# A change to a kernel

A Trainium2 kernel in raw Bass for eight cores. Each change is traced through the code before it is run; then its result is given, and at the end why.

## The inputs

The reference program's inputs, by name, type and shape, before any split over the cores:

~~~text
L0_attn_hidden_states: float32 [1, 1024, 256]
L0_attn_W_qkvz: float32 [256, 12288]
L0_attn_W_ba: float32 [256, 64]
L0_attn_conv_w: float32 [8192, 4]
L0_attn_dt_bias: float32 [32]
L0_attn_A_log: float32 [32]
L0_attn_norm_weight: float32 [128]
L0_attn_W_out: float32 [4096, 256]
L0_ffn_w_router: float32 [256, 16]
L0_ffn_we1: float32 [16, 256, 128]
L0_ffn_we3: float32 [16, 256, 128]
L0_ffn_we2: float32 [16, 128, 256]
L0_ffn_ws1: float32 [256, 512]
L0_ffn_ws3: float32 [256, 512]
L0_ffn_ws2: float32 [512, 256]
L0_c: float32 [1, 256]
L0_wmod: float32 [256, 1536]
~~~

## The kernel

This version passes the check below. Parts that the changes do not touch are left out, as marked.

~~~python
import numpy as np
import concourse.bass as bass
from concourse import mybir
from contextlib import ExitStack
F32 = mybir.dt.float32
F32R = mybir.dt.float32r
ALU = mybir.AluOpType
ACT = mybir.ActivationFunctionType
AX = mybir.AxisListType
CORES = 8
T, D = 1024, 256
C = 128
NC = T // C
OWN = NC - 1
KT = D // 128
NP = 16
NH = 2 * NP
PW = 768
QCOL, KCOL, VCOL, ZCOL = 0, 128, 256, 512
TAPS = 4
QT = C + TAPS - 1
NE, NS, TOPK = 16, 4, 4
NT = NE + NS
HB = 64
BB = 16
QB = 2 * BB
NB = C // BB
UG = 8
NU = 2 * NC
SLOTS = 100
PE_SLOTS = {
    "gate_rows": (-218,), "decays_turned": (-24,), "products_turned": (76,), "k": (49, 57), "v0": (67, 71),
    "nk": (95,), "kk": (100, 116), "v1": (121, 133), "qz": (142,), "kq": (160,), "vt": (175, 178, 178, 181),
    "y0": (210, 210), "kt": (204, 239), "u0": (230, 231), "y1": (231, 247), "u1": (245, 254), "z0": (253,),
    "zt": (262,), "t1": (279,), "g": (270, 281, 289, 290), "xo": (298,), "gr": (297, 314, 330, 335, 344, 359, 365),
    "ks": (307, 318, 333, 337, 351, 362, 369), "qs": (375,), "pu": (378,), "ot": (394,), "wo": (436,),
    "k@0": (-7, -1), "v0@0": (38, 92), "nk@0": (98,), "kk@0": (103, 107), "v1@0": (118, 119), "qz@0": (125,),
    "kq@0": (165,), "vt@0": (174, 179, 182, 187), "y0@0": (218, 222), "kt@0": (216, 239), "u0@0": (219, 235),
    "y1@0": (232, 249), "u1@0": (240, 254), "z0@0": (255,), "zt@0": (262,), "t1@0": (278,),
    "g@0": (273, 290, 290, 295), "xo@0": (298,), "gr@0": (296, 315, 328, 334, 343, 360, 365),
    "ks@0": (306, 321, 331, 340, 347, 361, 368), "qs@0": (372,), "pu@0": (377,), "ot@0": (393,), "wo@0": (436,),
    "k@15": (51, 57), "v0@15": (65, 73), "nk@15": (96,), "kk@15": (105, 116), "v1@15": (123, 134), "qz@15": (136,),
    "kq@15": (160,), "vt@15": (172, 180, 182, 183), "y0@15": (211, 216), "kt@15": (204, 233), "u0@15": (221, 230),
    "y1@15": (232, 239), "u1@15": (242, 257), "z0@15": (256,), "zt@15": (264,), "t1@15": (275,),
    "g@15": (275, 282, 285, 291), "xo@15": (312,), "gr@15": (292, 317, 340, 349, 362, 383, 395),
    "ks@15": (303, 319, 346, 357, 364, 384, 398), "qs@15": (417,), "pu@15": (444,), "ot@15": (502,),
    "wo@15": (550,),
}
ACT_SLOTS = {
    "exps": (-18,), "decay": (30,), "round": (32,), "k": (48, 59), "v0": (68, 85), "k_silu": (92,),
    "k_square": (92,), "kk": (104, 105, 113, 117), "v1": (123, 133), "qz": (137,), "q_silu": (145,),
    "v0_silu": (162,), "q_square": (156,), "v1_silu": (176,), "vt": (186, 187, 189, 199),
    "kt": (208, 213, 234, 236), "xf": (228, 244), "y1": (229, 241), "p": (239, 257), "z0": (252,), "zt": (266,),
    "t1": (290,), "g": (284, 299, 299, 301), "xo": (302,), "o1": (388,), "squares": (398,), "ogt": (401,),
    "round@0": (3,), "k@0": (49, 66), "v0@0": (76, 94), "k_silu@0": (100,), "k_square@0": (100,),
    "kk@0": (102, 103, 103, 110), "v1@0": (119, 122), "qz@0": (135,), "q_silu@0": (139,), "v0_silu@0": (147,),
    "q_square@0": (157,), "v1_silu@0": (182,), "vt@0": (187, 191, 192, 193), "kt@0": (213, 213, 232, 235),
    "xf@0": (230, 245), "y1@0": (224, 243), "p@0": (238, 259), "z0@0": (259,), "zt@0": (266,), "t1@0": (287,),
    "g@0": (278, 295, 297, 299), "xo@0": (302,), "o1@0": (387,), "squares@0": (394,), "ogt@0": (398,),
    "round@15": (32,), "k@15": (48, 60), "v0@15": (82, 85), "k_silu@15": (92,), "k_square@15": (92,),
    "kk@15": (105, 106, 111, 120), "v1@15": (122, 128), "qz@15": (136,), "q_silu@15": (145,), "v0_silu@15": (164,),
    "q_square@15": (151,), "v1_silu@15": (168,), "vt@15": (178, 190, 201, 202), "kt@15": (205, 206, 213, 230),
    "xf@15": (211, 256), "y1@15": (227, 244), "p@15": (246, 269), "z0@15": (259,), "zt@15": (270,), "t1@15": (271,),
    "g@15": (289, 290, 290, 311), "xo@15": (320,), "o1@15": (357,), "squares@15": (424,), "ogt@15": (433,),
}
DVE_SLOTS = {
    "gates": (-222,), "residual_gates": (16,), "softplus": (-75, -70, -8), "beta": (-184,), "products": (60,),
    "tables": (117,), "k_conv": (74, 77, 80), "nk": (91, 94, 98), "decays": (83, 83, 86, 101), "wl": (162,),
    "v0_conv": (98, 110, 117), "v1_conv": (130, 138, 160), "q_conv": (136, 141, 144), "kq": (155,),
    "substitute": (145, 154, 164), "turn": (191, 192), "y0": (202, 209), "u0": (213, 215), "turn_again": (214, 217),
    "st": (294, 302, 313, 320, 334, 355, 362), "r": (301, 309, 316, 330, 348, 357, 373), "o1": (381,), "o2": (382,),
    "acc": (424,), "k_conv@0": (66, 66, 81), "nk@0": (99, 102, 103), "decays@0": (83, 98, 104, 105), "wl@0": (153,),
    "v0_conv@0": (97, 113, 126), "v1_conv@0": (123, 133, 143), "q_conv@0": (126, 144, 156), "kq@0": (164,),
    "substitute@0": (156, 159, 171), "turn@0": (199, 206), "y0@0": (208, 213), "u0@0": (210, 224),
    "turn_again@0": (220, 228), "st@0": (293, 307, 312, 318, 335, 355, 363),
    "r@0": (301, 307, 316, 325, 348, 359, 366), "o1@0": (382,), "o2@0": (382,), "acc@0": (422,),
    "k_conv@15": (64, 75, 79), "nk@15": (92, 92, 96), "decays@15": (83, 90, 91, 101), "wl@15": (145,),
    "v0_conv@15": (99, 112, 116), "v1_conv@15": (128, 133, 161), "q_conv@15": (139, 145, 145), "kq@15": (155,),
    "substitute@15": (147, 152, 167), "turn@15": (198, 200), "y0@15": (205, 210), "u0@15": (210, 215),
    "turn_again@15": (213, 248), "st@15": (298, 299, 310, 316, 367, 371, 377),
    "r@15": (298, 300, 315, 351, 367, 371, 385), "o1@15": (421,), "o2@15": (490,), "acc@15": (537,),
}
POOL_SLOTS = {
# ... lines 84 to 87 left out
SP_SLOTS = {
# ... lines 89 to 94 left out
FIRST = ("gate_rows", "decays_turned", "products_turned", "exps", "decay", "gates", "residual_gates", "softplus", "beta",
         "products", "tables")
def order(slots):
    parts = [(n * SLOTS + at, n, i, name, j) for n in range(NP) for i, (name, ats) in enumerate(slots.items())
             if "@" not in name and (n == 0 or name not in FIRST)
             for j, at in enumerate(slots.get(f"{name}@{n}", ats))]
    return [(n, name, j) for _, n, _, name, j in sorted(parts)]
def history(j):
    return [u for u in range(4 * j, 4 * j + 4) if u % NC != OWN]
A_PARTS, I_PARTS = ("k", "v0", "nk", "kk", "v1", "qz", "kq", "vt"), ("y0", "kt", "u0", "y1", "u1", "z0", "zt", "t1", "g", "xo")
A_BANKS, I_BANKS = 2, 3
NORM = 54
C_ID = 0
C_MASK = C_ID + 4 * 128
C_ONE = C_MASK + QB
C_N = C_ONE + 1
class Count:
    def __init__(self, sem, per):
        self.sem, self.per, self.passed = sem, per, {}
    def need(self, eng, n, k):
        value = n * self.per + k
        if value > self.passed.get(eng, 0):
            eng.wait_ge(self.sem, value)
            self.passed[eng] = value
def adaln_block(nc, x, valid, w_qkvz, w_ba, conv_w, dt_bias, a_log, norm_w, w_out, w_router, we1, we3, we2,
                ws1, ws3, ws2, c_in, wmod, consts, d_alpha, d_last, d_blocks, d_inverses, out):
    ctx = ExitStack()
    with ctx:
        def sb(name, shape, dtype=F32):
            return ctx.enter_context(nc.sbuf_tensor(name, shape, dtype))
        def sem(name):
            return ctx.enter_context(nc.semaphore(name))
        def counted(name, per):
            return Count(sem(name), per)
        cst = sb("cst", [128, C_N])
# ... lines 130 to 153 left out
        xd = sb("xd", [128, NU, QB])
        xt = sb("xt", [128, NU, HB])
        xc = sb("xc", [128, NU, QB])
        yc = sb("yc", [128, NU, HB])
        xf = sb("xf", [128, NU, C])
        xo = sb("xo", [128, 2, C])
        gk = [sb(f"gk{i}", [128, NU, C]) for i in range(2)]
        st = sb("st", [128, 2, C])
# ... lines 162 to 175 left out
        shift = sb("shift", [128, KT, NC])
# ... lines 177 to 181 left out
        bank = [ctx.enter_context(nc.psum_tensor(f"bank{i}", [128, 512], F32)) for i in range(8)]
        A_RING, I_RING, STEP, OB = bank[0:2], bank[2:5], bank[5:7], bank[7]
        ident = cst[:, C_ID:C_ID + 128]
        ones = cst[:, C_ONE:C_ONE + 1]
        def bc(ap, shape):
            return ap.broadcast_to(shape)
        flags = {}
        def flag(name):
            if name not in flags:
                flags[name] = sem(name)
            return flags[name]
        steps = {}
        def link(eng, name, ins):
            steps[name] = steps.get(name, 0) + 1
            ins.then_inc(flag(name), 1)
            eng.wait_ge(flag(name), steps[name])
# ... lines 198 to 203 left out
        full = {part: counted(f"{part}_filled", len(PE_SLOTS[part])) for part in A_PARTS + I_PARTS}
# ... lines 205 to 225 left out
        blocks_stored, blocks_in = counted("blocks_in_dram", 16 * NB), counted("blocks_loaded", 16)
        base = counted("substitution_steps", 2 * (BB - 1))
        inverses_stored, xd_in = counted("inverses_in_dram", 16), counted("inverses_placed", 16 * NB)
        turned = counted("blocks_turned", 2)
        yc_ready, xc_added, xt_turned, xf_copied = (counted(w, 2) for w in (
            "level0_product", "level0_added", "level0_turned", "level0_copied"))
        y1_done, p_done = counted("level1_product", 2), counted("level1_added", 2)
        z0_done, zt_done, t1_done = (counted(w, 1) for w in ("first_last_product", "both_last_products", "second_added"))
        g_done, xo_done = counted("g_copied", 4), counted("own_inverse_turned", 1)
        ks_full, r_ready = counted("key_state_full", 2 * OWN), counted("r_ready", 2 * OWN)
        gr_full, st_ready = counted("state_step_full", 2 * OWN), counted("state_ready", 2 * OWN)
        qs_full, pu_full, pu_copied = (counted(w, 1) for w in ("query_state_full", "query_u_full", "query_u_copied"))
# ... lines 238 to 244 left out
        banks, before = {}, {}
# ... lines 246 to 250 left out
        def bank_of(n, part, j):
            return banks[n, part, j]
# ... lines 253 to 278 left out
        def flat(t):
            return t[:, :, :].rearrange("p a b -> p (a b)")
        BAB, MODB, GATEB = bank[4], bank[5], bank[6]
# ... lines 282 to 290 left out
        HE, QE = NE // 2, NE // 4
        def expert(t):
            if t < NE:
                return e_w1[t // QE][:, t % QE], e_w3[t // QE][:, t % QE], e_w2[t // HE][:, t % HE]
            return s_w1[:, t - NE], s_w3[:, t - NE], s_w2[:, t - NE]
# ... lines 296 to 305 left out
        block = ctx.enter_context(nc.Block())
        @block.sync
        def _(sp):
# ... lines 309 to 312 left out
            for i, slot in enumerate((0, 1, 3, 4)):
                sp.dma_start(wmod_sb[:, :, i * D:(i + 1) * D], wm_v[:, :, slot, :]).then_inc(flag("wmod_loaded"), 16)
            sp.dma_start(cst[:, :], consts).then_inc(flag("consts_loaded"), 16)
            sp.dma_start(vld[:, :], valid).then_inc(flag("valid_loaded"), 16)
            sp.dma_start(wba_sb, w_ba.rearrange("(k p) m -> p k m", p=128)).then_inc(flag("wba_loaded"), 16)
            sp.dma_start(dtb, bc(dt_bias.unsqueeze(0), [128, NH])).then_inc(flag("gates_loaded"), 16)
            sp.dma_start(alg, bc(a_log.unsqueeze(0), [128, NH])).then_inc(flag("gates_loaded"), 16)
            for i, slot in enumerate((2, 5)):
                sp.dma_start(wgate_sb[:, :, i * D:(i + 1) * D], wm_v[:, :, slot, :]).then_inc(flag("wgate_loaded"), 16)
            sp.dma_start(nw[:, :], norm_w.unsqueeze(1)).then_inc(flag("nw_loaded"), 16)
            def weights(n):
                par = n % 2
                split.need(sp, n - 2, 1)
                full["qz"].need(sp, n - 2, 1)
                sp.dma_start(wq[par][:, :, :], w_v[:, :, n * PW:(n + 1) * PW]).then_inc(w_in[par].sem, 16)
                k_conv.need(sp, n - 2, 1)
                q_conv.need(sp, n - 2, 1)
                v_conv[0].need(sp, n - 2, 1)
                v_conv[1].need(sp, n - 2, 1)
                sp.dma_start(cw[par][:, 0:1, :], cw_v[:, NP + n:NP + n + 1, :]).then_inc(cw_in[par].sem, 16)
                sp.dma_start(cw[par][:, 1:2, :], cw_v[:, n:n + 1, :]).then_inc(cw_in[par].sem, 16)
                sp.dma_start(cw[par][:, 2:4, :], cw_v[:, 2 * (NP + n):2 * (NP + n) + 2, :]).then_inc(cw_in[par].sem, 16)
            def decays(n):
                am_ready.need(sp, n - 1, 2)
                wl_ready.need(sp, n - 1, 1)
                amq_ready.need(sp, n - 1, 1)
                sp.dma_start(lt[:, :, :], bc(al_v[n:n + 1], [128, NU, C])).then_inc(al_in.sem, 16)
            def out_weights(n):
                wo_full.need(sp, n - 3, 1)
                sp.dma_start(wo[n % 3][:, :, :], wo_v[:, 2 * n:2 * n + 2, :]).then_inc(wo_in[n % 3].sem, 16)
            def gather(n):
                am_ready.need(sp, n, 2)
                blocks_in.need(sp, n - 2, 16)
                for b in range(NB):
                    sp.dma_start(d_blocks[n % 2, :, b].rearrange("u i t -> i u t"),
                                 am[n % 2][BB * b:BB * (b + 1), :, BB * b:BB * (b + 1)]).then_inc(blocks_stored.sem, 16)
            def load_blocks(n):
                blocks_stored.need(sp, n, blocks_stored.per)
                base.need(sp, n - 2, base.per)
                sp.dma_start(nt[n % 2][:, :, :].rearrange("p i t -> p (i t)"),
                             d_blocks[n % 2].rearrange("u b i t -> (u b) (i t)")).then_inc(blocks_in.sem, 16)
            def store_inverses(n):
                base.need(sp, n, base.per)
                xd_in.need(sp, n - 2, xd_in.per)
                sp.dma_start(d_inverses[n % 2].rearrange("u b i t -> (u b) (i t)"),
                             xg[n % 2][:, :, :].rearrange("p i t -> p (i t)")).then_inc(inverses_stored.sem, 16)
            def scatter(n):
                inverses_stored.need(sp, n, 16)
                full["u0"].need(sp, n - 1, 2)
                turned.need(sp, n - 1, 2)
                if n == 0:
                    sp.wait_ge(flag("pads_cleared"), 1)
                for b in range(NB):
                    at = BB * (b % 2)
                    sp.dma_start(xd[BB * b:BB * (b + 1), :, at:at + BB],
                                 d_inverses[n % 2, :, b].rearrange("u i t -> i u t")).then_inc(xd_in.sem, 16)
# ... lines 369 to 375 left out
            sp.wait_ge(flag("last_in_dram"), 16)
            sp.dma_start(lastb, bc(d_last.rearrange("h c -> (h c)").unsqueeze(0), [128, NH * NC])).then_inc(
                flag("last_spread"), 16)
            sp.wait_ge(flag("decays_in_dram"), 16)
# ... lines 380 to 419 left out
        PE = nc.tensor
        @block.tensor
        def _(pe):
# ... lines 423 to 447 left out
            last.then_inc(flag("gates_projected"), 1)
            def fill(n, part, j=0):
                held = before[n, part, j]
                if held is not None:
                    read = drained[held[1]]
                    read.need(pe, held[0], (held[2] + 1) * read.per // full[held[1]].per)
                return bank_of(n, part, j)
            def project(b, col, q):
                parts = [(w, h, k) for w, h in ((w_hi, h_hi), (w_hi, h_lo), (w_lo, h_hi)) for k in range(KT)]
                for i, (w, h, k) in enumerate(parts):
                    last = PE.matmul(b[:, :], w[:, k, col - KCOL:col - KCOL + 128], h[:, k, 512 * q:512 * (q + 1)],
                                     start=(i == 0), stop=(i == len(parts) - 1))
                return last
            def blocks(b, at, g, lhs, rhs, rows=(0, QB, HB, HB + QB), shift=0):
                for i in range(UG):
                    u = UG * g + i
                    for p in rows:
                        last = PE.matmul(b[p + shift:p + shift + QB, at + QB * i:at + QB * (i + 1)], lhs(u, p), rhs(u, p),
                                         start=True, stop=True)
                return last
            def block(t):
                return lambda u, p: t[p:p + QB, u, 0:QB]
            def turned_block(u, p):
                at = QB if p == HB + QB else 0
                return xt[p:p + QB, u, at:at + QB]
            def part(n, name, j):
# ... lines 474 to 525 left out
                elif name == "kq":
# ... lines 527 to 529 left out
                    sqq_ready.need(pe, n, 1)
                    PE.matmul(b[:, C:C + 1], sq_q[:, :], ones, start=True, stop=True).then_inc(full["kq"].sem, 1)
                elif name == "vt":
                    b = fill(n, name, j)
                    for h in range(2):
                        v_silu[h].need(pe, n, 1)
                    for i in range(4):
                        c, h = 2 * j + i // 2, i % 2
                        last = PE.transpose(b[:, C * i:C * (i + 1)], vT[:, h, C * c:C * (c + 1)], ident)
                    last.then_inc(full["vt"].sem, 1)
                elif name == "y0":
                    if n == 0:
                        pe.wait_ge(flag("tables_ready"), 1)
                    b = fill(n, name, j)
                    am_ready.need(pe, n, 2)
                    turned.need(pe, n, j + 1)
                    blocks(b, 0, j, lambda u, p: a[p:p + QB, u, p:p + QB], block(xc)).then_inc(
                        full["y0"].sem, 1)
                elif name == "kt":
                    b = fill(n, name, j)
                    for c in range(4 * j, min(4 * j + 4, OWN)):
                        last = PE.transpose(b[:, C * (c % 4):C * (c % 4 + 1)], keys[:, c, :], ident)
                    last.then_inc(full["kt"].sem, 1)
                elif name == "u0":
                    b = fill(n, name, j)
                    yc_ready.need(pe, n, j + 1)
                    blocks(b, 0, j, block(xd), block(yc)).then_inc(
                        full["u0"].sem, 1)
                elif name == "y1":
                    b = fill(n, name, j)
                    xc_added.need(pe, n, j + 1)
                    blocks(b, 0, j, lambda u, p: a[p:p + QB, u, p + QB:p + 2 * QB], block(xc), (0, HB), QB).then_inc(
                        full["y1"].sem, 1)
                elif name == "u1":
                    b = fill(n, name, j)
                    y1_done.need(pe, n, j + 1)
                    xt_turned.need(pe, n, j + 1)
                    for i in range(UG):
                        u, at = UG * j + i, QB * i
                        for p in (QB, HB + QB):
                            PE.matmul(b[p:p + QB, at:at + QB], turned_block(u, p), block(yc)(u, p), start=True, stop=True)
                        last = PE.matmul(b[HB:HB + QB, 256 + at:256 + at + QB], block(yc)(u, HB + QB),
                                         turned_block(u, HB + QB), start=True, stop=True)
                    last.then_inc(full["u1"].sem, 1)
                elif name in ("z0", "zt", "t1"):
                    b = fill(n, name)
                    zs = {"z0": 0, "zt": 1}.get(name)
                    ts = {"zt": 0, "t1": 1}.get(name)
                    if zs is not None:
                        p_done.need(pe, n, zs + 1)
                        xf_copied.need(pe, n, zs + 1)
                    if ts is not None:
                        (z0_done, zt_done)[ts].need(pe, n, 1)
                    rows = slice(0, HB) if name == "zt" else slice(HB, C)
# ... lines 584 to 607 left out
                elif name == "gr":
                    c = j
                    for h in range(2):
# ... lines 611 to 619 left out
                        PE.matmul(STEP[h][:, C:2 * C], gk[n % 2][:, NC * h + c, :],
                                  rr[:, h, :] if c else vp[n % 2][:, c, h, :], start=True, stop=True).then_inc(gr_full.sem, 1)
                elif name == "ks":
                    c = j + 1
                    for h in range(2):
                        st_ready.need(pe, n, 2 * (c - 1) + h + 1)
                        PE.matmul(STEP[h][:, 0:C], keys[:, c, :], st[:, h, :], start=True, stop=True).then_inc(
                            ks_full.sem, 1)
                elif name == "qs":
# ... lines 629 to 677 left out
            def down(t):
                pe.wait_ge(flag("hidden_ready"), t + 1)
                if t >= 2:
                    pe.wait_ge(flag("down_added"), t - 1)
                PE.matmul(bank[6 + t % 2][:, 0:D], gT[:, t % 4, :], expert(t)[2], start=True, stop=True).then_inc(
                    flag("down_full"), 1)
            for t in range(NT + 2):
# ... lines 685 to 689 left out
        def _(act):
            A = nc.scalar.activation
# ... lines 692 to 694 left out
            for c in range(NC):
                act.wait_ge(flag("rows_turned0"), KT * (c // 4) + 1)
                A(hT[:, 0, C * c:C * (c + 1)], bank[c // 4][:, C * (c % 4):C * (c % 4 + 1)], ACT.Identity,
                  bias=shift[:, 0, c:c + 1], scale=modc[:, 2:3]).then_inc(flag("hT_ready0"), 1)
            act.wait_ge(flag("hT_ready0"), NC)
            A(h_hi[:, 0, :], hT[:, 0, :], ACT.Copy).then_inc(flag("h_rounded"), 1)
            act.wait_ge(flag("hT_ready1"), NC)
            A(h_own[:, :, :], hT[:, :, T - QT:T], ACT.Copy).then_inc(flag("h_split"), 1)
            def group(g):
                return slice(UG * g, UG * (g + 1))
            def units(b, at, p, size, w):
                return b[p:p + size, at:at + UG * w].rearrange("p (u c) -> p u c", u=UG)
            def filled(n, name, j=0):
                full[name].need(act, n, j + 1)
                return bank_of(n, name, j)
            def part(n, name, j):
                if name == "exps":
# ... lines 712 to 715 left out
                    act.wait_ge(flag("b_copied"), 1)
                    A(tmp[7], tmp[5], ACT.Exp, scale=-1.0).then_inc(flag("exp_ready"), 1)
                elif name == "decay":
                    act.wait_ge(flag("g_ready"), 1)
                    A(tmp[3], tmp[4], ACT.Exp, scale=-1.0).then_inc(flag("alpha_ready"), 1)
                elif name == "round":
                    w_in[n % 2].need(act, n // 2, 16)
                    for name in ("k", "v0", "v1"):
                        full[name].need(act, n - 1, 2)
                    split.need(act, n - 1, 1)
                    A(w_hi[:, :, :], wq[n % 2][:, :, KCOL:ZCOL], ACT.Copy).then_inc(hi_ready.sem, 1)
                elif name in ("k", "v0", "v1"):
                    t = ("k", "v0", "v1").index(name)
# ... lines 729 to 737 left out
                    A(cacc[t][:, 512 * j:512 * (j + 1)], b, ACT.Copy,
                      scale=cw[n % 2][:, tap, TAPS - 1:TAPS]).then_inc(copied.sem, 1)
                elif name == "k_silu":
                    ks_full.need(act, n - 3, 2 * OWN)
# ... lines 742 to 798 left out
                        last = A(km[:, NC * h + c, :], b[:, C * (c % 4):C * (c % 4 + 1)], ACT.Copy, scale=wl[n % 2][:, h, c:c + 1])
                    last.then_inc(km_done.sem, 1)
                elif name == "xf":
                    xc_added.need(act, n, j + 1)
                    full["g"].need(act, n - 1, 4)
                    full["xo"].need(act, n - 1, 1)
                    for p in range(0, C, QB):
                        last = A(xf[p:p + QB, group(j), p:p + QB], xc[p:p + QB, group(j), :], ACT.Copy)
                    last.then_inc(xf_copied.sem, 1)
                elif name == "y1":
                    b = filled(n, name, j)
                    for p in (QB, HB + QB):
                        last = A(yc[p:p + QB, group(j), 0:QB], units(b, 0, p, QB, QB), ACT.Copy, scale=-1.0)
                    last.then_inc(y1_done.sem, 1)
                elif name == "p":
                    b = filled(n, "u1", j)
                    for p in (QB, HB + QB):
                        A(xf[p:p + QB, group(j), p - QB:p], units(b, 0, p, QB, QB), ACT.Copy)
                    xt_turned.need(act, n, j + 1)
                    A(xt[HB:HB + QB, group(j), QB:HB], units(b, 256, HB, QB, QB), ACT.Copy).then_inc(p_done.sem, 1)
                elif name in ("z0", "zt", "t1"):
                    b = filled(n, name)
                    if name != "t1":
                        g = group(0 if name == "z0" else 1)
                        last = A(yc[HB:C, g, :], units(b, 0, HB, HB, HB), ACT.Copy, scale=-1.0)
                    if name != "z0":
                        g = group(0 if name == "zt" else 1)
                        last = A(xf[HB:C, g, 0:HB], units(b, 0, 0 if name == "zt" else HB, HB, HB), ACT.Copy)
                    last.then_inc({"z0": z0_done, "zt": zt_done, "t1": t1_done}[name].sem, 1)
                elif name == "g":
                    gr_full.need(act, n - 2, 2 * OWN)
                    b = filled(n, name, j)
                    units_in = len(history(j))
                    A(gk[n % 2][:, 4 * j:4 * j + units_in, :].rearrange("p a b -> p (a b)"), b[:, 0:C * units_in],
                      ACT.Copy).then_inc(g_done.sem, 1)
                elif name == "xo":
                    pu_full.need(act, n - 1, 1)
                    b = filled(n, name)
                    A(xo[:, :, :].rearrange("p a b -> p (a b)"), b[:, 0:2 * C], ACT.Copy).then_inc(xo_done.sem, 1)
                elif name == "o1":
                    pu_full.need(act, n, 1)
                    o2_ready.need(act, n - 1, 1)
                    A(o1[:, :, :].rearrange("p a b -> p (a b)"), OB[:, 0:256], ACT.Copy).then_inc(pu_copied.sem, 1)
                elif name == "squares":
                    o2_ready.need(act, n, 1)
# ... lines 844 to 848 left out
                elif name == "ogt":
                    og_full.need(act, n, 1)
                    wo_full.need(act, n - 1, 1)
                    act.wait_ge(flag("nw_ready"), 1)
                    A(ogt[:, :, :].rearrange("p a b -> p (a b)"), OB[:, 0:256], ACT.Copy, scale=nw[:, :]).then_inc(
                        ogt_ready.sem, 1)
            for n, name, j in order(ACT_SLOTS):
                part(n, name, j)
            act.wait_ge(flag("rows_turned1"), 1)
            for k in range(KT):
                A(h2[:, k, :], bank[0][:, 128 * k:128 * (k + 1)], ACT.Identity, bias=modc[:, 4 + k:5 + k],
                  scale=modc[:, 6 + k:7 + k]).then_inc(flag("h2_ready"), 1)
            act.wait_ge(flag("logits_shifted"), 1)
            A(pv[:, 0:NE], lg, ACT.Exp).then_inc(flag("exp_logits"), 1)
# ... lines 863 to 867 left out
        V = nc.vector
        @block.vector
        def _(dve):
            def then(ins):
                link(dve, "dve_step", ins)
# ... lines 873 to 884 left out
            dve.wait_ge(flag("silu_c"), 1)
            V.tensor_copy(scb, bc(scT.unsqueeze(2), [128, KT, 128])).then_inc(flag("silu_c_spread"), 1)
            dve.wait_ge(flag("x_loaded"), 16)
            for c in range(NC):
# ... lines 889 to 922 left out
            def by_head(t):
                return t.rearrange("p (c g r) -> p c g r", c=NC, g=NP)
            def table(kind):
                return tab[:, :, kind, :, :]
            def heads_first(t):
                return t.rearrange("p (c g r) -> p g r c", c=NC, g=NP)
            def decay_products(n, q):
                al_in.need(dve, n, 16)
                d = lt[:, 4 * q:4 * q + 4, :].rearrange("p a b -> p (a b)")
                V.tensor_tensor_scan(d, d, cst[:, C_ID:C_ID + 512], 0.0, ALU.mult, ALU.add).then_inc(lt_ready.sem, 1)
            def group(g):
                return slice(UG * g, UG * (g + 1))
            def filled(n, name, j=0):
                full[name].need(dve, n, j + 1)
                return bank_of(n, name, j)
            def part(n, name, j):
# ... lines 939 to 1037 left out
                elif name in ("v0_conv", "v1_conv"):
# ... lines 1039 to 1043 left out
                    V.scalar_tensor_tensor(out=cacc[1 + h][:, :], in0=xpad[1 + h][:, j:j + T],
                                           scalar=taps[:, 2 + h, j:j + 1], in1=cacc[1 + h][:, :], op0=ALU.mult,
                                           op1=ALU.add).then_inc((v_tap[h] if j < TAPS - 2 else v_conv[h]).sem, 1)
                elif name == "q_conv":
                    qz_done.need(dve, n, 1)
# ... lines 1049 to 1051 left out
                    V.scalar_tensor_tensor(out=cq[:, :], in0=xq[:, j:j + C], scalar=taps[:, 1, j:j + 1], in1=cq[:, :],
                                           op0=ALU.mult, op1=ALU.add).then_inc((q_tap if j < TAPS - 2 else q_conv).sem, 1)
                elif name == "kq":
                    b = filled(n, name)
                    full["xo"].need(dve, n - 3, 1)
                    V.tensor_scalar(norms[:, 1, 0:1], b[:, C:C + 1], 1e-6, float(C), ALU.add, ALU.mult).then_inc(
                        nq_ready.sem, 1)
                    for h in range(2):
# ... lines 1060 to 1062 left out
                elif name == "substitute":
                    block, inverse = nt[n % 2], xg[n % 2]
                    if j == 0:
                        blocks_in.need(dve, n, 16)
                        inverses_stored.need(dve, n - 2, 16)
                        V.tensor_scalar(inverse[:, :, :], block[:, :, :], -1.0, None, ALU.mult).then_inc(base.sem, 1)
                        base.need(dve, n, 1)
                        V.memset(inverse[:, :, :].rearrange("p c t -> p (c t)")[:, 0:BB * BB:BB + 1], 1.0).then_inc(
                            base.sem, 1)
                    for i in ((1, 2, 3, 4), (5, 6, 7, 8), (9, 10, 11, 12, 13, 14))[j]:
                        rest = [128, i, BB - 1 - i]
                        base.need(dve, n, 2 * i)
                        V.tensor_tensor(pg[:, 0:i, i + 1:BB], bc(inverse[:, 0:i, i:i + 1], rest),
                                        bc(block[:, i:i + 1, i + 1:BB], rest), ALU.mult).then_inc(base.sem, 1)
                        base.need(dve, n, 2 * i + 1)
                        V.tensor_tensor(inverse[:, 0:i, i + 1:BB], inverse[:, 0:i, i + 1:BB], pg[:, 0:i, i + 1:BB],
                                        ALU.subtract).then_inc(base.sem, 1)
                elif name == "turn":
                    xd_in.need(dve, n, xd_in.per)
                    xf_copied.need(dve, n - 1, j + 1)
                    full["y1"].need(dve, n - 1, j + 1)
                    V.transpose(xc[:, group(j), :], xd[:, group(j), :]).then_inc(turned.sem, 1)
                elif name == "y0":
                    if n == 0:
                        dve.wait_ge(flag("gates_stored"), 1)
                    full[("zt", "t1")[j]].need(dve, n - 1, 1)
                    b = filled(n, name, j)
                    V.tensor_tensor(yc[:, group(j), 0:QB], b[:, 0:UG * QB].rearrange("p (u c) -> p u c", u=UG),
                                    bc(cst[:, C_MASK:C_MASK + QB].unsqueeze(1), [128, UG, QB]),
                                    ALU.mult).then_inc(yc_ready.sem, 1)
                elif name == "u0":
                    b = filled(n, name, j)
                    V.tensor_tensor(xc[:, group(j), :], b[:, 0:UG * QB].rearrange("p (u c) -> p u c", u=UG),
                                    xc[:, group(j), :], ALU.add).then_inc(xc_added.sem, 1)
                elif name == "turn_again":
                    xc_added.need(dve, n, j + 1)
                    full[("zt", "t1")[j]].need(dve, n - 1, 1)
                    if n == 0 and j == 0:
                        V.memset(xt[HB + QB:C, :, 0:QB], 0.0)
                    V.transpose(xt[0:HB + QB, group(j), 0:QB], xc[0:HB + QB, group(j), :])
                    V.transpose(xt[HB + QB:C, group(j), QB:HB], xc[HB + QB:C, group(j), :]).then_inc(xt_turned.sem, 1)
                elif name == "r":
                    c = j + 1
                    if c == 1:
                        vp_done.need(dve, n, 4)
                        pu_full.need(dve, n - 1, 1)
                    for h in range(2):
                        ks_full.need(dve, n, 2 * (c - 1) + h + 1)
                        V.scalar_tensor_tensor(out=rr[:, h, :], in0=STEP[h][:, 0:C],
                                               scalar=tab[:, n, 0, h, c:c + 1], in1=vp[n % 2][:, c, h, :],
                                               op0=ALU.mult, op1=ALU.add).then_inc(r_ready.sem, 1)
                elif name == "st":
                    c = j
# ... lines 1116 to 1200 left out
        def _(pool):
            P = nc.gpsimd
            pool.wait_ge(flag("pads_cleared"), 1)
            def rstds(part, count):
                pool.wait_ge(flag(f"variances{part}"), 1)
                link(pool, "pool_step", P.tensor_scalar(rstd[:, 0:count], mv[:, 0:count, 1], 1e-5, None, ALU.add))
                P.tensor_tensor(rstd[:, 0:count], rstd[:, 0:count], nhalf[:, 0:count], ALU.pow).then_inc(
                    flag(f"rstd{part}"), 1)
# ... lines 1209 to 1239 left out
_INS = ["L0_attn_W_qkvz", "L0_attn_W_ba", "L0_attn_conv_w", "L0_attn_dt_bias", "L0_attn_A_log",
        "L0_attn_norm_weight", "L0_attn_W_out", "L0_ffn_w_router", "L0_ffn_we1", "L0_ffn_we3", "L0_ffn_we2",
        "L0_ffn_ws1", "L0_ffn_ws3", "L0_ffn_ws2", "L0_c", "L0_wmod"]
def constants():
    c = np.zeros((128, C_N), np.float32)
    c[:, C_ID:C_ID + 512] = np.tile(np.eye(128), (1, 4))
    r, q = np.arange(128)[:, None] % QB, np.arange(QB)[None, :]
    c[:, C_MASK:C_MASK + QB] = -1.0 * (r // BB > q // BB)
    c[:, C_ONE] = 1.0
    return c
def kernel(**inputs):
# ... lines 1251 to 1254 left out
    args.append(nc.dram_tensor("in_x", (T, D), F32, kind="ExternalInput").ap())
    args.append(nc.dram_tensor("in_valid", (128, NC), F32, kind="ExternalInput").ap())
    for name in _INS:
        a = np.ascontiguousarray(inputs[name])
        shared[f"in_{name}"] = a
        args.append(nc.dram_tensor(f"in_{name}", a.shape, F32, kind="ExternalInput").ap())
    shared["in_constants"] = constants()
    args.append(nc.dram_tensor("in_constants", (128, C_N), F32, kind="ExternalInput").ap())
    args.append(nc.dram_tensor("decays", (NH, NC, C), F32, kind="Internal").ap())
    args.append(nc.dram_tensor("last_decays", (NH, NC), F32, kind="Internal").ap())
    args.append(nc.dram_tensor("diagonal_blocks", (2, NU, NB, BB, BB), F32, kind="Internal").ap())
    args.append(nc.dram_tensor("block_inverses", (2, NU, NB, BB, BB), F32, kind="Internal").ap())
    args.append(nc.dram_tensor("out_0", (C, D), F32, kind="ExternalOutput").ap())
# ... lines 1268 to 1277 left out
~~~

## The check

Each version is built for the chip and then run in the instruction-level simulator with its race detector on. The run must end, and the outputs must be finite and agree with the reference within bounds. A version can fail by a data race, a semaphore race, a deadlock, NaN or inf, wrong values, a read of memory that it has not written, or a refusal by the build. The simulator fills memory that was never written with NaN and refuses most reads of bytes that still belong to an earlier tile.

## Change 1, to the kernel above

~~~diff
--- before.py
+++ after.py
@@ -31,17 +31,17 @@
 PE_SLOTS = {
     "gate_rows": (-218,), "decays_turned": (-24,), "products_turned": (76,), "k": (49, 57), "v0": (67, 71),
     "nk": (95,), "kk": (100, 116), "v1": (121, 133), "qz": (142,), "kq": (160,), "vt": (175, 178, 178, 181),
-    "y0": (210, 210), "kt": (204, 239), "u0": (230, 231), "y1": (231, 247), "u1": (245, 254), "z0": (253,),
+    "y0": (210,), "kt": (204, 239), "u0": (231,), "y1": (247,), "u1": (254,), "z0": (257,),
     "zt": (262,), "t1": (279,), "g": (270, 281, 289, 290), "xo": (298,), "gr": (297, 314, 330, 335, 344, 359, 365),
     "ks": (307, 318, 333, 337, 351, 362, 369), "qs": (375,), "pu": (378,), "ot": (394,), "wo": (436,),
     "k@0": (-7, -1), "v0@0": (38, 92), "nk@0": (98,), "kk@0": (103, 107), "v1@0": (118, 119), "qz@0": (125,),
-    "kq@0": (165,), "vt@0": (174, 179, 182, 187), "y0@0": (218, 222), "kt@0": (216, 239), "u0@0": (219, 235),
-    "y1@0": (232, 249), "u1@0": (240, 254), "z0@0": (255,), "zt@0": (262,), "t1@0": (278,),
+    "kq@0": (165,), "vt@0": (174, 179, 182, 187), "y0@0": (222,), "kt@0": (216, 239), "u0@0": (235,),
+    "y1@0": (249,), "u1@0": (254,), "z0@0": (255,), "zt@0": (262,), "t1@0": (278,),
     "g@0": (273, 290, 290, 295), "xo@0": (298,), "gr@0": (296, 315, 328, 334, 343, 360, 365),
     "ks@0": (306, 321, 331, 340, 347, 361, 368), "qs@0": (372,), "pu@0": (377,), "ot@0": (393,), "wo@0": (436,),
     "k@15": (51, 57), "v0@15": (65, 73), "nk@15": (96,), "kk@15": (105, 116), "v1@15": (123, 134), "qz@15": (136,),
-    "kq@15": (160,), "vt@15": (172, 180, 182, 183), "y0@15": (211, 216), "kt@15": (204, 233), "u0@15": (221, 230),
-    "y1@15": (232, 239), "u1@15": (242, 257), "z0@15": (256,), "zt@15": (264,), "t1@15": (275,),
+    "kq@15": (160,), "vt@15": (172, 180, 182, 183), "y0@15": (216,), "kt@15": (204, 233), "u0@15": (230,),
+    "y1@15": (239,), "u1@15": (257,), "z0@15": (260,), "zt@15": (264,), "t1@15": (275,),
     "g@15": (275, 282, 285, 291), "xo@15": (312,), "gr@15": (292, 317, 340, 349, 362, 383, 395),
     "ks@15": (303, 319, 346, 357, 364, 384, 398), "qs@15": (417,), "pu@15": (444,), "ot@15": (502,),
     "wo@15": (550,),
@@ -50,34 +50,34 @@
     "exps": (-18,), "decay": (30,), "round": (32,), "k": (48, 59), "v0": (68, 85), "k_silu": (92,),
     "k_square": (92,), "kk": (104, 105, 113, 117), "v1": (123, 133), "qz": (137,), "q_silu": (145,),
     "v0_silu": (162,), "q_square": (156,), "v1_silu": (176,), "vt": (186, 187, 189, 199),
-    "kt": (208, 213, 234, 236), "xf": (228, 244), "y1": (229, 241), "p": (239, 257), "z0": (252,), "zt": (266,),
+    "kt": (208, 213, 234, 236), "xf": (244,), "y1": (241,), "p": (257,), "z0": (260,), "zt": (266,),
     "t1": (290,), "g": (284, 299, 299, 301), "xo": (302,), "o1": (388,), "squares": (398,), "ogt": (401,),
     "round@0": (3,), "k@0": (49, 66), "v0@0": (76, 94), "k_silu@0": (100,), "k_square@0": (100,),
     "kk@0": (102, 103, 103, 110), "v1@0": (119, 122), "qz@0": (135,), "q_silu@0": (139,), "v0_silu@0": (147,),
     "q_square@0": (157,), "v1_silu@0": (182,), "vt@0": (187, 191, 192, 193), "kt@0": (213, 213, 232, 235),
-    "xf@0": (230, 245), "y1@0": (224, 243), "p@0": (238, 259), "z0@0": (259,), "zt@0": (266,), "t1@0": (287,),
+    "xf@0": (245,), "y1@0": (243,), "p@0": (259,), "z0@0": (262,), "zt@0": (266,), "t1@0": (287,),
     "g@0": (278, 295, 297, 299), "xo@0": (302,), "o1@0": (387,), "squares@0": (394,), "ogt@0": (398,),
     "round@15": (32,), "k@15": (48, 60), "v0@15": (82, 85), "k_silu@15": (92,), "k_square@15": (92,),
     "kk@15": (105, 106, 111, 120), "v1@15": (122, 128), "qz@15": (136,), "q_silu@15": (145,), "v0_silu@15": (164,),
     "q_square@15": (151,), "v1_silu@15": (168,), "vt@15": (178, 190, 201, 202), "kt@15": (205, 206, 213, 230),
-    "xf@15": (211, 256), "y1@15": (227, 244), "p@15": (246, 269), "z0@15": (259,), "zt@15": (270,), "t1@15": (271,),
+    "xf@15": (256,), "y1@15": (244,), "p@15": (269,), "z0@15": (272,), "zt@15": (275,), "t1@15": (278,),
     "g@15": (289, 290, 290, 311), "xo@15": (320,), "o1@15": (357,), "squares@15": (424,), "ogt@15": (433,),
 }
 DVE_SLOTS = {
     "gates": (-222,), "residual_gates": (16,), "softplus": (-75, -70, -8), "beta": (-184,), "products": (60,),
     "tables": (117,), "k_conv": (74, 77, 80), "nk": (91, 94, 98), "decays": (83, 83, 86, 101), "wl": (162,),
     "v0_conv": (98, 110, 117), "v1_conv": (130, 138, 160), "q_conv": (136, 141, 144), "kq": (155,),
-    "substitute": (145, 154, 164), "turn": (191, 192), "y0": (202, 209), "u0": (213, 215), "turn_again": (214, 217),
+    "substitute": (145, 154, 164), "turn": (192,), "y0": (209,), "u0": (215,), "turn_again": (217,),
     "st": (294, 302, 313, 320, 334, 355, 362), "r": (301, 309, 316, 330, 348, 357, 373), "o1": (381,), "o2": (382,),
     "acc": (424,), "k_conv@0": (66, 66, 81), "nk@0": (99, 102, 103), "decays@0": (83, 98, 104, 105), "wl@0": (153,),
     "v0_conv@0": (97, 113, 126), "v1_conv@0": (123, 133, 143), "q_conv@0": (126, 144, 156), "kq@0": (164,),
-    "substitute@0": (156, 159, 171), "turn@0": (199, 206), "y0@0": (208, 213), "u0@0": (210, 224),
-    "turn_again@0": (220, 228), "st@0": (293, 307, 312, 318, 335, 355, 363),
+    "substitute@0": (156, 159, 171), "turn@0": (206,), "y0@0": (213,), "u0@0": (224,),
+    "turn_again@0": (228,), "st@0": (293, 307, 312, 318, 335, 355, 363),
     "r@0": (301, 307, 316, 325, 348, 359, 366), "o1@0": (382,), "o2@0": (382,), "acc@0": (422,),
     "k_conv@15": (64, 75, 79), "nk@15": (92, 92, 96), "decays@15": (83, 90, 91, 101), "wl@15": (145,),
     "v0_conv@15": (99, 112, 116), "v1_conv@15": (128, 133, 161), "q_conv@15": (139, 145, 145), "kq@15": (155,),
-    "substitute@15": (147, 152, 167), "turn@15": (198, 200), "y0@15": (205, 210), "u0@15": (210, 215),
-    "turn_again@15": (213, 248), "st@15": (298, 299, 310, 316, 367, 371, 377),
+    "substitute@15": (147, 152, 167), "turn@15": (200,), "y0@15": (210,), "u0@15": (215,),
+    "turn_again@15": (248,), "st@15": (298, 299, 310, 316, 367, 371, 377),
     "r@15": (298, 300, 315, 351, 367, 371, 385), "o1@15": (421,), "o2@15": (490,), "acc@15": (537,),
 }
 POOL_SLOTS = {
@@ -226,10 +226,10 @@
         blocks_stored, blocks_in = counted("blocks_in_dram", 16 * NB), counted("blocks_loaded", 16)
         base = counted("substitution_steps", 2 * (BB - 1))
         inverses_stored, xd_in = counted("inverses_in_dram", 16), counted("inverses_placed", 16 * NB)
-        turned = counted("blocks_turned", 2)
-        yc_ready, xc_added, xt_turned, xf_copied = (counted(w, 2) for w in (
+        turned = counted("blocks_turned", 1)
+        yc_ready, xc_added, xt_turned, xf_copied = (counted(w, 1) for w in (
             "level0_product", "level0_added", "level0_turned", "level0_copied"))
-        y1_done, p_done = counted("level1_product", 2), counted("level1_added", 2)
+        y1_done, p_done = counted("level1_product", 1), counted("level1_added", 1)
         z0_done, zt_done, t1_done = (counted(w, 1) for w in ("first_last_product", "both_last_products", "second_added"))
         g_done, xo_done = counted("g_copied", 4), counted("own_inverse_turned", 1)
         ks_full, r_ready = counted("key_state_full", 2 * OWN), counted("r_ready", 2 * OWN)
@@ -358,8 +358,8 @@
                              xg[n % 2][:, :, :].rearrange("p i t -> p (i t)")).then_inc(inverses_stored.sem, 16)
             def scatter(n):
                 inverses_stored.need(sp, n, 16)
-                full["u0"].need(sp, n - 1, 2)
-                turned.need(sp, n - 1, 2)
+                full["u0"].need(sp, n - 1, 1)
+                turned.need(sp, n - 1, 1)
                 if n == 0:
                     sp.wait_ge(flag("pads_cleared"), 1)
                 for b in range(NB):
@@ -458,11 +458,10 @@
                     last = PE.matmul(b[:, :], w[:, k, col - KCOL:col - KCOL + 128], h[:, k, 512 * q:512 * (q + 1)],
                                      start=(i == 0), stop=(i == len(parts) - 1))
                 return last
-            def blocks(b, at, g, lhs, rhs, rows=(0, QB, HB, HB + QB), shift=0):
-                for i in range(UG):
-                    u = UG * g + i
+            def blocks(b, lhs, rhs, rows=(0, QB, HB, HB + QB), shift=0):
+                for u in range(NU):
                     for p in rows:
-                        last = PE.matmul(b[p + shift:p + shift + QB, at + QB * i:at + QB * (i + 1)], lhs(u, p), rhs(u, p),
+                        last = PE.matmul(b[p + shift:p + shift + QB, QB * u:QB * (u + 1)], lhs(u, p), rhs(u, p),
                                          start=True, stop=True)
                 return last
             def block(t):
@@ -540,10 +539,10 @@
                 elif name == "y0":
                     if n == 0:
                         pe.wait_ge(flag("tables_ready"), 1)
-                    b = fill(n, name, j)
+                    b = fill(n, name)
                     am_ready.need(pe, n, 2)
-                    turned.need(pe, n, j + 1)
-                    blocks(b, 0, j, lambda u, p: a[p:p + QB, u, p:p + QB], block(xc)).then_inc(
+                    turned.need(pe, n, 1)
+                    blocks(b, lambda u, p: a[p:p + QB, u, p:p + QB], block(xc)).then_inc(
                         full["y0"].sem, 1)
                 elif name == "kt":
                     b = fill(n, name, j)
@@ -551,33 +550,33 @@
                         last = PE.transpose(b[:, C * (c % 4):C * (c % 4 + 1)], keys[:, c, :], ident)
                     last.then_inc(full["kt"].sem, 1)
                 elif name == "u0":
-                    b = fill(n, name, j)
-                    yc_ready.need(pe, n, j + 1)
-                    blocks(b, 0, j, block(xd), block(yc)).then_inc(
+                    b = fill(n, name)
+                    yc_ready.need(pe, n, 1)
+                    blocks(b, block(xd), block(yc)).then_inc(
                         full["u0"].sem, 1)
                 elif name == "y1":
-                    b = fill(n, name, j)
-                    xc_added.need(pe, n, j + 1)
-                    blocks(b, 0, j, lambda u, p: a[p:p + QB, u, p + QB:p + 2 * QB], block(xc), (0, HB), QB).then_inc(
+                    b = fill(n, name)
+                    xc_added.need(pe, n, 1)
+                    blocks(b, lambda u, p: a[p:p + QB, u, p + QB:p + 2 * QB], block(xc), (0, HB), QB).then_inc(
                         full["y1"].sem, 1)
                 elif name == "u1":
-                    b = fill(n, name, j)
-                    y1_done.need(pe, n, j + 1)
-                    xt_turned.need(pe, n, j + 1)
-                    for i in range(UG):
-                        u, at = UG * j + i, QB * i
+                    b = fill(n, name)
+                    y1_done.need(pe, n, 1)
+                    xt_turned.need(pe, n, 1)
+                    for u in range(NU):
+                        cols = slice(QB * u, QB * (u + 1))
                         for p in (QB, HB + QB):
-                            PE.matmul(b[p:p + QB, at:at + QB], turned_block(u, p), block(yc)(u, p), start=True, stop=True)
-                        last = PE.matmul(b[HB:HB + QB, 256 + at:256 + at + QB], block(yc)(u, HB + QB),
-                                         turned_block(u, HB + QB), start=True, stop=True)
+                            PE.matmul(b[p:p + QB, cols], turned_block(u, p), block(yc)(u, p), start=True, stop=True)
+                        last = PE.matmul(b[HB:HB + QB, cols], block(yc)(u, HB + QB), turned_block(u, HB + QB),
+                                         start=True, stop=True)
                     last.then_inc(full["u1"].sem, 1)
                 elif name in ("z0", "zt", "t1"):
                     b = fill(n, name)
                     zs = {"z0": 0, "zt": 1}.get(name)
                     ts = {"zt": 0, "t1": 1}.get(name)
                     if zs is not None:
-                        p_done.need(pe, n, zs + 1)
-                        xf_copied.need(pe, n, zs + 1)
+                        p_done.need(pe, n, 1)
+                        xf_copied.need(pe, n, 1)
                     if ts is not None:
                         (z0_done, zt_done)[ts].need(pe, n, 1)
                     rows = slice(0, HB) if name == "zt" else slice(HB, C)
@@ -704,6 +703,8 @@
                 return slice(UG * g, UG * (g + 1))
             def units(b, at, p, size, w):
                 return b[p:p + size, at:at + UG * w].rearrange("p (u c) -> p u c", u=UG)
+            def narrow(b, p):
+                return b[p:p + QB, :].rearrange("p (u c) -> p u c", u=NU)
             def filled(n, name, j=0):
                 full[name].need(act, n, j + 1)
                 return bank_of(n, name, j)
@@ -799,23 +800,23 @@
                         last = A(km[:, NC * h + c, :], b[:, C * (c % 4):C * (c % 4 + 1)], ACT.Copy, scale=wl[n % 2][:, h, c:c + 1])
                     last.then_inc(km_done.sem, 1)
                 elif name == "xf":
-                    xc_added.need(act, n, j + 1)
+                    xc_added.need(act, n, 1)
                     full["g"].need(act, n - 1, 4)
                     full["xo"].need(act, n - 1, 1)
                     for p in range(0, C, QB):
-                        last = A(xf[p:p + QB, group(j), p:p + QB], xc[p:p + QB, group(j), :], ACT.Copy)
+                        last = A(xf[p:p + QB, :, p:p + QB], xc[p:p + QB, :, :], ACT.Copy)
                     last.then_inc(xf_copied.sem, 1)
                 elif name == "y1":
-                    b = filled(n, name, j)
+                    b = filled(n, name)
                     for p in (QB, HB + QB):
-                        last = A(yc[p:p + QB, group(j), 0:QB], units(b, 0, p, QB, QB), ACT.Copy, scale=-1.0)
+                        last = A(yc[p:p + QB, :, 0:QB], narrow(b, p), ACT.Copy, scale=-1.0)
                     last.then_inc(y1_done.sem, 1)
                 elif name == "p":
-                    b = filled(n, "u1", j)
+                    b = filled(n, "u1")
                     for p in (QB, HB + QB):
-                        A(xf[p:p + QB, group(j), p - QB:p], units(b, 0, p, QB, QB), ACT.Copy)
-                    xt_turned.need(act, n, j + 1)
-                    A(xt[HB:HB + QB, group(j), QB:HB], units(b, 256, HB, QB, QB), ACT.Copy).then_inc(p_done.sem, 1)
+                        A(xf[p:p + QB, :, p - QB:p], narrow(b, p), ACT.Copy)
+                    xt_turned.need(act, n, 1)
+                    A(xt[HB:HB + QB, :, QB:HB], narrow(b, HB), ACT.Copy).then_inc(p_done.sem, 1)
                 elif name in ("z0", "zt", "t1"):
                     b = filled(n, name)
                     if name != "t1":
@@ -837,6 +838,7 @@
                     A(xo[:, :, :].rearrange("p a b -> p (a b)"), b[:, 0:2 * C], ACT.Copy).then_inc(xo_done.sem, 1)
                 elif name == "o1":
                     pu_full.need(act, n, 1)
+                    qs_full.need(act, n, 1)
                     o2_ready.need(act, n - 1, 1)
                     A(o1[:, :, :].rearrange("p a b -> p (a b)"), OB[:, 0:256], ACT.Copy).then_inc(pu_copied.sem, 1)
                 elif name == "squares":
@@ -1079,28 +1081,27 @@
                                         ALU.subtract).then_inc(base.sem, 1)
                 elif name == "turn":
                     xd_in.need(dve, n, xd_in.per)
-                    xf_copied.need(dve, n - 1, j + 1)
-                    full["y1"].need(dve, n - 1, j + 1)
-                    V.transpose(xc[:, group(j), :], xd[:, group(j), :]).then_inc(turned.sem, 1)
+                    xf_copied.need(dve, n - 1, 1)
+                    full["y1"].need(dve, n - 1, 1)
+                    V.transpose(flat(xc), flat(xd)).then_inc(turned.sem, 1)
                 elif name == "y0":
                     if n == 0:
                         dve.wait_ge(flag("gates_stored"), 1)
-                    full[("zt", "t1")[j]].need(dve, n - 1, 1)
-                    b = filled(n, name, j)
-                    V.tensor_tensor(yc[:, group(j), 0:QB], b[:, 0:UG * QB].rearrange("p (u c) -> p u c", u=UG),
-                                    bc(cst[:, C_MASK:C_MASK + QB].unsqueeze(1), [128, UG, QB]),
+                    full["t1"].need(dve, n - 1, 1)
+                    b = filled(n, name)
+                    V.tensor_tensor(yc[:, :, 0:QB], b[:, :].rearrange("p (u c) -> p u c", u=NU),
+                                    bc(cst[:, C_MASK:C_MASK + QB].unsqueeze(1), [128, NU, QB]),
                                     ALU.mult).then_inc(yc_ready.sem, 1)
                 elif name == "u0":
-                    b = filled(n, name, j)
-                    V.tensor_tensor(xc[:, group(j), :], b[:, 0:UG * QB].rearrange("p (u c) -> p u c", u=UG),
-                                    xc[:, group(j), :], ALU.add).then_inc(xc_added.sem, 1)
+                    b = filled(n, name)
+                    V.tensor_tensor(flat(xc), b[:, :], flat(xc), ALU.add).then_inc(xc_added.sem, 1)
                 elif name == "turn_again":
-                    xc_added.need(dve, n, j + 1)
-                    full[("zt", "t1")[j]].need(dve, n - 1, 1)
-                    if n == 0 and j == 0:
+                    xc_added.need(dve, n, 1)
+                    full["t1"].need(dve, n - 1, 1)
+                    if n == 0:
                         V.memset(xt[HB + QB:C, :, 0:QB], 0.0)
-                    V.transpose(xt[0:HB + QB, group(j), 0:QB], xc[0:HB + QB, group(j), :])
-                    V.transpose(xt[HB + QB:C, group(j), QB:HB], xc[HB + QB:C, group(j), :]).then_inc(xt_turned.sem, 1)
+                    V.transpose(xt[0:HB + QB, :, 0:QB], xc[0:HB + QB, :, :])
+                    V.transpose(xt[HB + QB:C, :, QB:HB], xc[HB + QB:C, :, :]).then_inc(xt_turned.sem, 1)
                 elif name == "r":
                     c = j + 1
                     if c == 1:
~~~

### Trace

1. Hunks in order.
 - `PE_SLOTS`, `ACT_SLOTS`, `DVE_SLOTS`: `y0`, `u0`, `y1`, `u1`, `xf`, `p`, `turn`, `turn_again` get one slot per head instead of two; `z0` moves on PE and ACT; at head 15 ACT `zt` and `t1` move too.
 - Counters: `turned`, `yc_ready`, `xc_added`, `xt_turned`, `xf_copied`, `y1_done`, `p_done` go from per 2 to per 1.
 - SP `scatter`: counts become 1.
 - PE: `blocks` loops over all 16 units; `y0`, `u0`, `y1`, `u1`, `z0` lose their `j`; `u1` puts its third product in the same columns as the others.
 - ACT: `narrow` is added; `xf`, `y1`, `p` cover 16 units; `o1` gains a `qs_full` wait.
 - DVE: `turn`, `y0`, `u0`, `turn_again` cover 16 units; the `zt`/`t1` choice becomes `t1`.

2. Counts. `full` takes `len(PE_SLOTS[part])`, so `y0`, `u0`, `y1` and `u1` become per 1 on their own. `full["u0"].need(sp, n - 1, 1)` at n=0 is value 0 and is skipped; at n=7 it is 7, the value after heads 0 to 6; at n=15 it is 15. Each part increments once per head: `blocks(...).then_inc`, `last.then_inc(xf_copied.sem, 1)`, `then_inc(p_done.sem, 1)`. In `fill`, the target is `(held[2] + 1) * read.per // full.per` = 1·1//1 = 1 if `drained` maps as its users suggest (partly left out: `drained`, `banks`, `before`). All printed `need` calls on the changed counters ask for 1.

3. Does one bank hold 16 units? `QB * u` runs 0..32, 256..288 at u=8, and 480..512 at u=15. That is 512 fp32, or 2 KiB, exactly one bank. Each matmul writes 32 columns.

4. Does the third `u1` product collide with the first two? They write rows 32–63 and 96–127; the third writes `b[HB:HB + QB, cols]`, rows 64–95. The rows are disjoint, and each quadrant is fed from one row tile: quadrant 1 from rows 32, quadrants 2 and 3 from rows 96. Every matmul has `start=True`, and the Trainium skill (PSUM) states that this clears bits only over the bank and the quadrants written, not data. No column accumulates, so the clear harms nothing. The reader `narrow(b, HB)` takes rows 64–95 over all 512 columns, matching `xt[HB:HB + QB, :, QB:HB]`, shape [32,16,32].

5. Operand shapes. `narrow` gives [32,16,32] against `yc[p:p+QB, :, 0:QB]` and `xf[..., p-QB:p]`, both [32,16,32]. DVE `y0` multiplies [128,16,32] by a mask broadcast to the same shape; one tensor comes from PSUM. DVE `u0` has `flat(xc)`, `b[:, :]`, `flat(xc)`, all [128,512], again one PSUM tensor. `flat` is defined in the enclosing function. `turn` on [128,512] yields 32×32 blocks, unit u at columns 32u..32u+32, the same element order as the two 8-unit halves. `units` stays for `z0`/`zt`/`t1`, where 64·8 = 512.

6. Overwrites across heads. `xc`: `turn` waits `xf_copied` and `full["y1"]` of n−1; the reading PE `y0` comes earlier in PE order, and MATMULs complete in program order by the TensorE page. `yc` and `xt`: DVE now waits for `t1` of n−1 for both halves. PE `t1` follows `zt`, `z0`, `u1` and `u0`, and waits for `zt_done`, so ACT's `z0` and `zt` writes to `yc` are behind it. `p` writes `xt` after `xt_turned`, itself after that `t1`. `xf` keeps its `g` and `xo` waits. `xd` keeps `u0` and `turned`. Within a head, DVE `u0` overwrites `xc` only after PE `u0`, which follows PE `y0`; ACT `y1` overwrites `yc` only after PE `y1`, which follows PE `u0`.

7. Could the coarser parts deadlock? Take heads n and n+1, with slots relative to n. DVE: `r0` 301, `st1` 302, `r1` 309, then `y0'` 309 (tie, lower head first), `st2` 313, `u0'` 315, `r2` 316, `turn_again'` 317, `st3` 320. PE: `ks0` 307, `y0'` 310, `gr1` 314, `ks1` 318, `gr2` 330, `u0'` 331, `ks2` 333. `st1` needs `gr1`, behind `y0'`, which needs `turn'` at 292: closed. `r1` needs `ks1`, which needs `st1`. `u0'` needs DVE `y0'`, which is behind `r1` only. `r2` needs `ks2`, just after `u0'`. No cycle.

8. The tail. PE: `y1'` 347, `k`(n+3) 349, `u1'` 354, `z0'` 357, `k1`(n+3) 357 after it, `gr5` 359, `zt'` 362. ACT: `y1'` 341, `xf'` 344, `k`(n+3) 348, `q_square`(n+2) 356, `p'` 357, `k1` 359, `z0'` 360. `z0'` waits on `p'`, whose predecessors need PE work up to 354 and DVE `q_conv` at 344; that DVE work needs only `gr4` 344. `k1` on ACT precedes ACT `z0'`, and PE `k1` does not wait for it. DVE `st5` 355 needs `gr5`, after `z0'`: reachable.

9. Special heads. Head 0: PE `z0` 255 waits ACT `p` 259; ACT `k1` of head 2 also falls at 259 but sorts after `p`, and its PE part at 257 follows `z0`. That tie is the tightest and goes the right way. Head 15: `turn_again` at 248 follows head 14's `r4` (tie, lower head first), which needs `ks4` at 251, before `u1` at 257. PE `t1` 275 precedes `g0` 275 by dictionary order. ACT `p` 269, `z0` 272, `zt` 275, `t1` 278 stay in dependency order.

10. Ring order. With three banks in PE order: `kt0` b0, `y0` b1, `u0` b2, `kt1` b0, `y1` b1, `u1` b2, `z0` b0, `zt` b1, `g0` b2. Each refill needs a reader already earlier: `y1` needs `yc_ready`, `u1` needs `xc_added`, `z0` needs ACT `kt` at 236. The allocation is partly left out; a plain ring gives no cycle.

11. `o1` adds `qs_full`, value n+1. PE `qs` precedes `pu` in all three tables (375/378, 372/377, 417/444), so the wait is already met when `pu_full` is; the `qs` increment line is partly left out.

12. Weighing. No fault follows from the printed lines. The riskiest access is `u1`'s third product in shared columns, closed by the distinct quadrant `b[HB:HB + QB, cols]` and the `filled(n, "u1")` wait. Remaining doubt sits in the hidden bank allocation and slot order, with deadlock the likeliest alternative. The forecast is a pass.

Verdict before the run: it passes the check (chance of passing: 86 in 100).

### Result

The version passed the check.

## Why change 1 passed

A near version deadlocked:

~~~text
DeadlockException: Deadlock detected!
simulate(): machine quiescent with 16 timeline(s) still parked — deadlock:
  Core 0: ACT waits for PE, PE waits for ACT.
  Core 0: ACT is stuck at I-8461 (Activation, kernel.py:824): z0_filled (S
~~~

From that version to this one (the hunks that bear on the fault; one other is left out):

~~~diff
--- before.py
+++ after.py
@@ -32,5 +32,5 @@
     "gate_rows": (-218,), "decays_turned": (-24,), "products_turned": (76,), "k": (49, 57), "v0": (67, 71),
     "nk": (95,), "kk": (100, 116), "v1": (121, 133), "qz": (142,), "kq": (160,), "vt": (175, 178, 178, 181),
-    "y0": (210,), "kt": (204, 239), "u0": (231,), "y1": (247,), "u1": (254,), "z0": (253,),
+    "y0": (210,), "kt": (204, 239), "u0": (231,), "y1": (247,), "u1": (254,), "z0": (257,),
     "zt": (262,), "t1": (279,), "g": (270, 281, 289, 290), "xo": (298,), "gr": (297, 314, 330, 335, 344, 359, 365),
     "ks": (307, 318, 333, 337, 351, 362, 369), "qs": (375,), "pu": (378,), "ot": (394,), "wo": (436,),
@@ -42,5 +42,5 @@
     "k@15": (51, 57), "v0@15": (65, 73), "nk@15": (96,), "kk@15": (105, 116), "v1@15": (123, 134), "qz@15": (136,),
     "kq@15": (160,), "vt@15": (172, 180, 182, 183), "y0@15": (216,), "kt@15": (204, 233), "u0@15": (230,),
-    "y1@15": (239,), "u1@15": (257,), "z0@15": (256,), "zt@15": (264,), "t1@15": (275,),
+    "y1@15": (239,), "u1@15": (257,), "z0@15": (260,), "zt@15": (264,), "t1@15": (275,),
     "g@15": (275, 282, 285, 291), "xo@15": (312,), "gr@15": (292, 317, 340, 349, 362, 383, 395),
     "ks@15": (303, 319, 346, 357, 364, 384, 398), "qs@15": (417,), "pu@15": (444,), "ot@15": (502,),
@@ -51,15 +51,15 @@
     "k_square": (92,), "kk": (104, 105, 113, 117), "v1": (123, 133), "qz": (137,), "q_silu": (145,),
     "v0_silu": (162,), "q_square": (156,), "v1_silu": (176,), "vt": (186, 187, 189, 199),
-    "kt": (208, 213, 234, 236), "xf": (244,), "y1": (241,), "p": (257,), "z0": (252,), "zt": (266,),
+    "kt": (208, 213, 234, 236), "xf": (244,), "y1": (241,), "p": (257,), "z0": (260,), "zt": (266,),
     "t1": (290,), "g": (284, 299, 299, 301), "xo": (302,), "o1": (388,), "squares": (398,), "ogt": (401,),
     "round@0": (3,), "k@0": (49, 66), "v0@0": (76, 94), "k_silu@0": (100,), "k_square@0": (100,),
     "kk@0": (102, 103, 103, 110), "v1@0": (119, 122), "qz@0": (135,), "q_silu@0": (139,), "v0_silu@0": (147,),
     "q_square@0": (157,), "v1_silu@0": (182,), "vt@0": (187, 191, 192, 193), "kt@0": (213, 213, 232, 235),
-    "xf@0": (245,), "y1@0": (243,), "p@0": (259,), "z0@0": (259,), "zt@0": (266,), "t1@0": (287,),
+    "xf@0": (245,), "y1@0": (243,), "p@0": (259,), "z0@0": (262,), "zt@0": (266,), "t1@0": (287,),
     "g@0": (278, 295, 297, 299), "xo@0": (302,), "o1@0": (387,), "squares@0": (394,), "ogt@0": (398,),
     "round@15": (32,), "k@15": (48, 60), "v0@15": (82, 85), "k_silu@15": (92,), "k_square@15": (92,),
     "kk@15": (105, 106, 111, 120), "v1@15": (122, 128), "qz@15": (136,), "q_silu@15": (145,), "v0_silu@15": (164,),
     "q_square@15": (151,), "v1_silu@15": (168,), "vt@15": (178, 190, 201, 202), "kt@15": (205, 206, 213, 230),
-    "xf@15": (256,), "y1@15": (244,), "p@15": (269,), "z0@15": (259,), "zt@15": (270,), "t1@15": (271,),
+    "xf@15": (256,), "y1@15": (244,), "p@15": (269,), "z0@15": (272,), "zt@15": (275,), "t1@15": (278,),
     "g@15": (289, 290, 290, 311), "xo@15": (320,), "o1@15": (357,), "squares@15": (424,), "ogt@15": (433,),
 }
~~~

Merging two halves into one makes `z0` depend on the whole of `p`: PE asks `p_done.need(pe, n, 1)`, and `p` begins with `filled(n, "u1")`. Each queue follows its slot table, so `u1` must precede `z0` on PE and `p` must precede `z0` on ACT. In the parent, `"p": (239, 257)` released the first half before ACT `z0` at 252.

The near version kept the old `z0` slots. In ordinary heads PE has `z0` at 253 ahead of `u1` at 254, and ACT has `z0` at 252 ahead of `p` at 257. ACT `z0` waits for `z0_filled`; PE `z0` waits for `p_done`; `p` stands behind ACT `z0`, and also needs `u1`, which stands behind PE `z0`. The message names ACT stuck on `z0_filled`, and PE waiting for ACT. That PE's wait is `p_done` is likely, since the message does not print it, and head 1 is likely the first: head 0 has `u1` 254 before `z0` 255, and its tie at 259 puts `p` first by dictionary order.

This version moves PE `z0` to 257 and ACT `z0` to 260, and head 15 to 260 and 272. The rule comes from the code, and the message confirms it. The added `qs_full` wait plays no part in this.

On a chip. No chip run of this version is shown, and a pass in the simulator leaves that open.

The trace in hindsight. The forecast was right. Steps 8 and 9 decided it: they put `u1'` 354 before `z0'` 357 on PE and `p'` 357 before `z0'` 360 on ACT, and `p` 269 before `z0` 272 on ACT at head 15. They do not state the order of `u1` and `z0` on PE at heads 0 and 15, or of `p` and `z0` on ACT at head 0; the tables give 254 before 255, 257 before 260, and 259 before 262.

Step 7 is false in "which is behind `r1` only": DVE `y0'` at 309 also stands behind `st0` 294, `r0` 301 and `st1` 302. The chain still closes. Step 8 is false in the same way in "needs only `gr4` 344": the DVE work before `q_conv` at 344 includes `r3` at 330, which waits for `ks3` at 337. That is earlier on PE, so the order still closes. Step 1 says that PE `z0` loses its `j`; it had none, and the branch shared with `zt` drops `zs + 1`.

Steps 2 and 10 rested on the left-out bank assignment, step 7 on the left-out `st` body, and step 11 on the left-out `qs` increment. The pass settles in the simulator that these close without deadlock or race. Step 12 ranked `u1`'s shared columns riskiest; the near run points at the slot order of `z0`.

To carry over. When two half-steps with their own counts are merged into one, recheck each consumer that needed only the first half: on every in-order queue, and in every special-case slot table, it must now come after the whole merged step.
